# A change to a kernel

A Trainium2 kernel in raw Bass. Each change is traced through the code before it is run; then its result is given, and at the end why.

## The inputs

From the reference program:

~~~python
kernel_name = 'mk_adj_ffn_d4_adj_r2_65ee2d'
~~~

The reference program's inputs, by name, type and shape:

~~~text
x: float32 [16, 512, 128]
adj: float32 [512, 512]
L0_gnn_Wg0: float32 [128, 128]
L0_gnn_bg0: float32 [128]
L0_gnn_Wg1: float32 [128, 128]
L0_gnn_bg1: float32 [128]
L0_gnn_Wih: float32 [4, 512, 128]
L0_gnn_Whh: float32 [4, 512, 128]
L0_gnn_bih: float32 [4, 512]
L0_gnn_bhh: float32 [4, 512]
L0_ffn_Wg: float32 [8, 128]
L0_ffn_bg: float32 [8]
L0_ffn_W1: float32 [8, 512, 128]
L0_ffn_b1: float32 [8, 512]
L0_ffn_W2: float32 [8, 128, 512]
L0_ffn_b2: float32 [8, 128]
L1_gnn_alpha_train: float32 [512]
L1_gnn_w: float32 [128, 128]
L1_gnn_d: float32 [128]
L1_gnn_fc_in_w: float32 [128, 128]
L1_gnn_fc_in_b: float32 [128]
L1_ffn_Wr: float32 [128, 8]
L1_ffn_br: float32 [8]
L1_ffn_W1: float32 [8, 128, 256]
L1_ffn_b1: float32 [8, 256]
L1_ffn_W2: float32 [8, 256, 128]
L1_ffn_b2: float32 [8, 128]
L1_ffn_gamma: float32 [128]
L1_ffn_beta: float32 [128]
L2_gnn_W1: float32 [128, 128]
L2_gnn_b1: float32 [128]
L2_gnn_W2: float32 [128, 128]
L2_gnn_b2: float32 [128]
L2_ffn_Wg: float32 [128, 8]
L2_ffn_bg: float32 [8]
L2_ffn_bias: float32 [8]
L2_ffn_W1: float32 [8, 128, 256]
L2_ffn_b1: float32 [8, 256]
L2_ffn_W2: float32 [8, 256, 128]
L2_ffn_b2: float32 [8, 128]
L3_gnn_W_lin: float32 [128, 128]
L3_gnn_W_val: float32 [128, 128]
L3_gnn_a: float32 [4, 32]
L3_gnn_W_out: float32 [128, 128]
L3_gnn_src: int32 [256]
L3_gnn_dst: int32 [256]
L3_ffn_gamma: float32 [128]
L3_ffn_beta: float32 [128]
L3_ffn_Wr: float32 [128, 8]
L3_ffn_br: float32 [8]
L3_ffn_W1: float32 [8, 128, 256]
L3_ffn_b1: float32 [8, 256]
L3_ffn_W2: float32 [8, 256, 128]
L3_ffn_b2: float32 [8, 128]
~~~

## The kernel

This version passes the check below. Parts that the changes do not touch are left out, as marked.

~~~python
import math
from contextlib import ExitStack
import concourse.bass as bass
import numpy as np
from concourse import mybir
F32 = mybir.dt.float32
BF16 = mybir.dt.bfloat16
ALU = mybir.AluOpType
ACT = mybir.ActivationFunctionType
AX = mybir.AxisListType
P = 128
N = 512
NB = N // P
ds = bass.ds
# ... lines 15 to 26 left out
                def _(sp):
                    for s in self.held:
                        sp.sem_clear(s)
        self.stack.close()
class Count:
    def __init__(self):
        self.n = 0
    def next(self):
        self.n += 1
        return self.n
    def restart(self):
        self.n = 0
def constants(nc, sb, C):
    C.ident = sb("ident", [P, P])
    C.ones = sb("ones", [P, P])
    C.zero = sb("zero", [P, 1])
    C.lneps = sb("lneps", [P, 1])
    with Signals(nc) as signal:
        made = signal("const_made")
        with nc.Block() as block:
            @block.gpsimd
            def _(pool):
                nc.gpsimd.memset(C.ident[:, :], 0.0).then_inc(made, 1)
                nc.gpsimd.memset(C.ones[:, :], 1.0).then_inc(made, 1)
                nc.gpsimd.memset(C.zero[:, :], 0.0).then_inc(made, 1)
                nc.gpsimd.memset(C.lneps[:, :], 1e-5).then_inc(made, 1)
                pool.wait_ge(made, 4)
                nc.gpsimd.affine_select(out=C.ident[:, :], in_=C.ident[:, :], compare_op=ALU.not_equal, fill=1.0,
                                        base=0, pattern=[[-1, P]], channel_multiplier=1).then_inc(made, 1)
def tridiagonalize(nc, C, adj_d, adjT_d, V, G, ER, DR):
# ... lines 57 to 59 left out
    with ExitStack() as ctx:
        def sb(name, shape, dt=F32):
            return ctx.enter_context(nc.sbuf_tensor("h_" + name, shape, dt))
        signal = ctx.enter_context(Signals(nc))
        def sem(name):
            return signal("h_" + name)
# ... lines 66 to 88 left out
        parts = [sb("parts%d" % m, [P, NB, N], BF16) for m in range(3)]
# ... lines 90 to 105 left out
        loaded, made, ch = sem("loaded"), sem("masks_made"), sem("chain")
# ... lines 107 to 136 left out
            def _(sp):
                sp.dma_start(A[:, :, 0:N], adj_d).then_inc(loaded, 16)
                sp.dma_start(AT[:, :, :], adjT_d).then_inc(loaded, 16)
# ... lines 140 to 156 left out
            def _(act):
                act.wait_ge(root_in, 1)
                act.sem_clear(root_in)
                nc.scalar.activation(root[:, :], deg[:, :], ACT.Sqrt).then_inc(root_out, 1)
                act.wait_ge(row_out, 1)
                act.sem_clear(row_out)
                nc.scalar.activation(rowS[:, :], bcast[:, :], ACT.Copy).then_inc(row_sb, 1)
                split_parts(act, 0)
            @block.tensor
            def _(pe):
                pe.wait_ge(diag_in, 1)
                pe.sem_clear(diag_in)
                nc.tensor.matmul(bcast[:, :], C.ones[:, :], diag[:, :, :].rearrange("p b m -> p (b m)"),
                                 start=True, stop=True).then_inc(row_out, 1)
# ... lines 171 to 232 left out
        for ph in range(NB):
            L, c0 = NB - ph, ph * P
            live = slice(ph, NB)
            with nc.Block() as block:
                @block.vector
                def _(dve):
# ... lines 239 to 241 left out
                    for panel in range(ph * P // PW, (ph + 1) * P // PW):
                        done = Count()
                        for j in range(PW):
                            J, q = 2 * j, j % 2
                            xm = XM[:, q, live, :]
                            first, x, below = xm[:, :, FIRST], xm[:, :, XC], xm[:, :, BELOW]
# ... lines 248 to 452 left out
            def _(pe):
                pe.wait_ge(diag_in, 1)
                pe.sem_clear(diag_in)
                nc.tensor.matmul(bcast[:, :], C.ones[:, :], diag[:, :, :].rearrange("p b m -> p (b m)"), start=True,
                                 stop=True).then_inc(row_out, 1)
def eigenvectors(nc, C, G, ER, DR, V, U, UT, dbg=None):
# ... lines 459 to 463 left out
    with ExitStack() as zctx:
        Z = zctx.enter_context(nc.sbuf_tensor("e_Z", [P, NB, N], F32))
        with ExitStack() as ctx:
            def sb(name, shape, dt=F32):
                return ctx.enter_context(nc.sbuf_tensor("e_" + name, shape, dt))
            signal = ctx.enter_context(Signals(nc))
            def sem(name):
                return signal("e_" + name)
            made, ch, root_in, root_out = sem("made"), sem("chain"), sem("root_in"), sem("root_out")
            D, E2, ES = sb("D", [P, N]), sb("E2", [P, N]), sb("ES", [P, N])
# ... lines 474 to 477 left out
            X, u, CNT = sb("X", [P, W]), sb("u", [P, 2, W]), sb("CNT", [P, W])
# ... lines 479 to 481 left out
            PB = [sb("PB%d" % b, [P, CH + 2, 2, W]) for b in range(2)]
# ... lines 483 to 578 left out
            with nc.Block() as block:
                @block.vector
                def _(dve):
# ... lines 582 to 589 left out
                    def count_below(done):
# ... lines 591 to 596 left out
                        with dve.Fori(0, HALF // CH // 2) as pair:
                            done = Count()
                            for b in range(2):
                                B, S = PB[b], scal[b]
# ... lines 601 to 643 left out
                        both = PB[0][:, 0:2, :, :].rearrange("p k h w -> p k (h w)")
# ... lines 645 to 897 left out
                def _(act):
                    act.wait_ge(root_in, 1)
                    nc.scalar.activation(LO[:, :], LO[:, :], ACT.Sqrt).then_inc(root_out, 1)
                    act.wait_ge(root_in, 2)
                    nc.scalar.activation(t1[:, :], t1[:, :], ACT.Sqrt).then_inc(root_out, 1)
# ... lines 903 to 1039 left out
        with ExitStack() as ctx:
            def sb(name, shape, dt=F32):
                return ctx.enter_context(nc.sbuf_tensor("q_" + name, shape, dt))
            signal = ctx.enter_context(Signals(nc))
            def sem(name):
                return signal("q_" + name)
# ... lines 1046 to 1049 left out
            pw, pwT, XT = sb("pw", [P, 2, NB, P]), sb("pwT", [P, 2, NB, P]), sb("XT", [P, 2, NB, P])
# ... lines 1051 to 1055 left out
                def _(pool):
                    nc.gpsimd.affine_select(out=up[:, :], in_=C.ones[:, :], compare_op=ALU.is_gt, fill=0.0, base=0,
                                            pattern=[[1, P]], channel_multiplier=-1).then_inc(made, 1)
                    nc.gpsimd.affine_select(out=lw[:, :], in_=C.ones[:, :], compare_op=ALU.is_gt, fill=0.0, base=0,
                                            pattern=[[-1, P]], channel_multiplier=1).then_inc(made, 1)
# ... lines 1061 to 1149 left out
B, S, D, T = 16, 512, 128, 64
E = 8
# ... lines 1152 to 1154 left out
def load(nc, C, pairs, name="x"):
    with Signals(nc) as signal:
        done = signal(name + "_weights_in")
        with nc.Block() as block:
            @block.sync
            def _(sp):
                for dst, src in pairs:
                    sp.dma_start(dst, src).then_inc(done, 16)
                sp.wait_ge(done, 16 * len(pairs))
                sp.sem_clear(done)
def statistics(nc, C, signal, src, mean, rstd, name, pairs=()):
    with ExitStack() as ctx:
# ... lines 1167 to 1171 left out
        ch, var_in, sd_out = signal(name + "_ln_chain"), signal(name + "_ln_var"), signal(name + "_ln_sd_out")
        weights_in = signal(name + "_weights_in")
# ... lines 1174 to 1176 left out
                def _(sp):
                    for dst, dram in pairs:
                        sp.dma_start(dst, dram).then_inc(weights_in, 16)
                    sp.wait_ge(weights_in, 16 * len(pairs))
# ... lines 1181 to 1221 left out
            def _(act):
                act.wait_ge(var_in, 1)
                act.sem_clear(var_in)
                nc.scalar.activation(sd[:, :], v[:, :], ACT.Sqrt).then_inc(sd_out, 1)
def normalize(nc, dve, ch, done, dst, X, mean, rstd, tile0, n):
    for k in range(n):
        ins = nc.vector.tensor_scalar(dst[:, k, :], X[:, ds(tile0 + k, 1), :].rearrange("p o d -> p (o d)"),
                                      mean[:, ds(tile0 + k, 1)], rstd[:, ds(tile0 + k, 1)], ALU.subtract, ALU.mult)
    return ins
def top2(nc, dve, ch, done, LG, RI, n, rows, W, want_exp):
    V_ = nc.vector
# ... lines 1233 to 1254 left out
    V_.tensor_reduce(r, o2, AX.X, ALU.max).then_inc(ch, 1)
# ... lines 1256 to 1273 left out
def all_experts(nc, C, signal, X, XT, W1, W2, b1, b2, CB, name, F, func):
    NU, UC = E * F // 256, 2
    GT = 4
    with ExitStack() as bctx:
        def sb(nm, shape, dt=F32):
            return bctx.enter_context(nc.sbuf_tensor(f"{name}_{nm}", shape, dt))
        def sem(nm):
            return signal(f"{name}_{nm}")
        CG, CT = sb("CG", [P, GT * E]), sb("CT", [E, S])
        hs = sb("hs", [P, 2, UC, S])
        ACC = sb("ACC", [P, GT, D])
        hp = bctx.enter_context(nc.psum_tensor(f"{name}_hp", [P, 2, UC, S], F32))
        yp = bctx.enter_context(nc.psum_tensor(f"{name}_yp", [P, 2, GT, D], F32))
        cp = bctx.enter_context(nc.psum_tensor(f"{name}_cp", [E, S], F32))
        bp = bctx.enter_context(nc.psum_tensor(f"{name}_bp", [P, GT, D], F32))
        cg_full, cp_full, ct_full, bp_full = sem("cg_full"), sem("cp_full"), sem("ct_full"), sem("bp_full")
        h_full, hs_full, y_full, y_free = sem("h_full"), sem("hs_full"), sem("y_full"), sem("y_free")
        ch2, warm = sem("ch2"), sem("warm")
        with nc.Block() as block:
            @block.tensor
            def _(pe):
                pe.sem_inc(y_free, 2)
                with pe.Fori(0, B) as g:
                    rows_t = XT[:, ds(g, 1), :].rearrange("p o s -> p (o s)")
                    def up(u):
                        for c in range(UC):
                            col = (u * UC + c) * P
                            nc.tensor.matmul(hp[:, u % 2, c, :], W1[:, col // F, col % F:col % F + P], rows_t,
                                             start=True, stop=True).then_inc(h_full, 1)
                    def down(u):
                        pe.wait_ge(y_free, 1)
                        pe.sem_inc(y_free, -1)
                        pe.wait_ge(hs_full, UC)
                        pe.sem_inc(hs_full, -UC)
# ... lines 1308 to 1311 left out
                        ins.then_inc(y_full, 1)
                    up(0)
                    for u in range(NU):
                        if u + 1 < NU:
                            up(u + 1)
                        if u == 0:
                            pe.wait_ge(cg_full, 1)
                            pe.sem_inc(cg_full, -1)
                            for k in range(GT):
                                ins = nc.tensor.transpose(cp[:, k * P:(k + 1) * P], CG[:, k * E:(k + 1) * E], C.ident[:, :])
                            ins.then_inc(cp_full, 1)
                        down(u)
                        if u == 0:
                            pe.wait_ge(ct_full, 1)
                            pe.sem_inc(ct_full, -1)
                            for k in range(GT):
                                ins = nc.tensor.matmul(bp[:, k, :], CT[:, k * P:(k + 1) * P], b2[:, :], start=True, stop=True)
                            ins.then_inc(bp_full, 1)
            @block.scalar
            def _(act):
                nc.scalar.activation(CT[:, 0:1], b2[:, 0:1], func).then_inc(warm, 1)
                act.wait_ge(warm, 1)
                with act.Fori(0, B) as g:
                    for u in range(NU):
                        for c in range(UC):
                            act.wait_ge(h_full, 1)
                            act.sem_inc(h_full, -1)
                            nc.scalar.activation(hs[:, u % 2, c, :], hp[:, u % 2, c, :], func,
                                                 bias=b1[:, u * UC + c:u * UC + c + 1]).then_inc(hs_full, 1)
                        if u == 0:
                            act.wait_ge(cp_full, 1)
                            act.sem_inc(cp_full, -1)
                            nc.scalar.copy(CT[:, :], cp[:, :]).then_inc(ct_full, 1)
            @block.vector
            def _(dve):
                V_ = nc.vector
                with dve.Fori(0, B) as g:
                    done = Count()
                    V_.tensor_copy(CG[:, :], CB[:, ds(g * GT, GT), :].rearrange("p a b -> p (a b)")).then_inc(ch2, 1)
                    dve.wait_ge(ch2, done.next())
                    dve.sem_inc(cg_full, 1)
                    dve.wait_ge(bp_full, 1)
                    dve.sem_inc(bp_full, -1)
                    V_.tensor_copy(ACC[:, :, :], bp[:, :, :]).then_inc(ch2, 1)
                    dve.wait_ge(ch2, done.next())
                    for u in range(NU):
                        e = u * UC * P // F
                        dve.wait_ge(y_full, 1)
                        dve.sem_inc(y_full, -1)
                        for k in range(GT):
                            ins = V_.scalar_tensor_tensor(ACC[:, k, :], yp[:, u % 2, k, :], CG[:, k * E + e:k * E + e + 1],
                                                          ACC[:, k, :], ALU.mult, ALU.add)
                            if k == GT - 1:
                                ins.then_inc(ch2, 1)
                                dve.wait_ge(ch2, done.next())
                        dve.sem_inc(y_free, 1)
                    xs = X[:, ds(g * GT, GT), :].rearrange("p a b -> p (a b)")
                    V_.tensor_tensor(xs, xs, flat(ACC[:, :, :]), ALU.add).then_inc(ch2, 1)
# ... lines 1370 to 1485 stand in the diff
        def sb(nm, shape, dt=F32):
            return ctx.enter_context(nc.sbuf_tensor(f"{name}_{nm}", shape, dt))
# ... lines 1488 to 1495 stand in the diff
        br = sb("br", [P, E])
        br2 = sb("br2", [P, E])
        RI = sb("RI", [P, E])
        XT = sb("XT", [P, B, S])
        mean, rstd = sb("mean", [P, T]), sb("rstd", [P, T])
        XG = sb("XG", [P, 2, GT, D])
# ... lines 1502 to 1509 stand in the diff
            gm, bt = sb("gm", [P, D]), sb("bt", [P, D])
            pairs += [(gm[:, :], w["gamma"].partition_broadcast(P)), (bt[:, :], w["beta"].partition_broadcast(P))]
        if post:
            YB = sb("YB", [P, T, D])
        statistics(nc, C, signal, X, mean, rstd, name, pairs)
        with ExitStack() as actx:
            LG = actx.enter_context(nc.sbuf_tensor(f"{name}_LG", [P, T, E], F32))
            tp = actx.enter_context(nc.psum_tensor(f"{name}_tp", [P, 2, S], F32))
            lp = actx.enter_context(nc.psum_tensor(f"{name}_lp", [P, T * E], F32))
            xg_full, xg_free = [sem(f"xg_full{b}") for b in range(2)], [sem(f"xg_free{b}") for b in range(2)]
            tp_full, xt_full = [sem(f"tp_full{b}") for b in range(2)], [sem(f"xt_full{b}") for b in range(2)]
            ch, lg_full = sem("ch"), sem("lg_full")
            with nc.Block() as block:
                @block.vector
                def _(dve):
                    V_ = nc.vector
                    with dve.Fori(0, B // 2) as i:
                        done = Count()
                        for b in range(2):
                            dve.wait_ge(xg_free[b], 1)
                            dve.sem_inc(xg_free[b], -1)
                            ins = normalize(nc, dve, ch, done, XG[:, b], X, mean, rstd, (i * 2 + b) * GT, GT)
                            if affine:
                                ins.then_inc(ch, 1)
                                dve.wait_ge(ch, done.next())
                                V_.tensor_tensor(XG[:, b], XG[:, b], gm[:, :].unsqueeze(1).broadcast_to([P, GT, D]), ALU.mult).then_inc(ch, 1)
                                dve.wait_ge(ch, done.next())
                                ins = V_.tensor_tensor(XG[:, b], XG[:, b], bt[:, :].unsqueeze(1).broadcast_to([P, GT, D]), ALU.add)
# ... lines 1538 to 1540 left out
                    if not by_batch:
# ... lines 1542 to 1546 left out
                def _(pe):
                    for b in range(2):
                        pe.sem_inc(xg_free[b], 1)
                    with pe.Fori(0, B // 2) as i:
                        for b in range(2):
                            pe.wait_ge(xg_full[b], 1)
                            pe.sem_inc(xg_full[b], -1)
                            for k in range(GT):
                                ins = nc.tensor.transpose(tp[:, b, k * P:(k + 1) * P], XG[:, b, k, :], C.ident[:, :])
                            ins.then_inc(tp_full[b], 1)
                        if not by_batch:
                            for b in range(2):
                                pe.wait_ge(xt_full[b], 1)
                                pe.sem_inc(xt_full[b], -1)
                                for k in range(GT):
                                    ins = nc.tensor.matmul(lp[:, ds((i * 2 + b) * GT * E + k * E, E)], xts[:, b, k * P:(k + 1) * P],
# ... lines 1563 to 1565 left out
                def _(act):
                    with act.Fori(0, B // 2) as i:
                        for b in range(2):
                            act.wait_ge(tp_full[b], 1)
                            act.sem_inc(tp_full[b], -1)
                            ins = nc.scalar.copy(XT[:, ds(i * 2 + b, 1), :].rearrange("p o s -> p (o s)"), tp[:, b, :])
                            ins.then_inc(xg_free[b], 1)
                            if not by_batch:
                                nc.scalar.copy(xts[:, b, :], tp[:, b, :]).then_inc(xt_full[b], 1)
            with ExitStack() as rctx:
                rows, n = (B, 1) if by_batch else (P, T)
                def rs(nm, shape):
                    return rctx.enter_context(nc.sbuf_tensor(f"{name}_{nm}", shape, F32))
                tiles = {k: rs("r_" + k, [P, T]) for k in ("m", "d", "r", "w1")}
                tiles |= {k: rs("r_" + k, [P, T, E]) for k in ("o1", "o2", "l2")}
                W = {k: t[0:rows, 0:n] for k, t in tiles.items() if k in ("m", "d", "r", "w1")}
                W |= {k: tiles[k][0:rows, 0:n, :] for k in ("o1", "o2", "l2")}
                exp_in, exp_out = sem("exp_in"), sem("exp_out")
                made = sem("ri_made")
                if by_batch:
                    XM = rs("XM", [P, B])
                    lb = rs("lb", [B, 1, E])
                    rw, ex = rs("rw", [B, 1, E]), rs("ex", [B, 1, E])
# ... lines 1589 to 1595 stand in the diff
                    W["cb"] = CB[:, :, :]
                with nc.Block() as block:
                    @block.gpsimd
                    def _(pool):
                        nc.gpsimd.iota(RI[:, :], pattern=[[-1, E]], base=E, channel_multiplier=0,
                                       allow_small_or_imprecise_dtypes=True).then_inc(made, 1)
                        if by_batch:
                            nc.gpsimd.memset(bdm[:, :, :], 0.0).then_inc(made, 1)
                            pool.wait_ge(made, 2)
                            nc.gpsimd.affine_select(out=bdm[:, :, :], in_=bdm[:, :, :], compare_op=ALU.not_equal, fill=1.0,
                                                    base=0, pattern=[[-1, B], [0, E]], channel_multiplier=1).then_inc(made, 1)
                    @block.scalar
                    def _(act):
                        for _ in range(2 if by_batch else 0):
                            act.wait_ge(exp_in, 1)
                            act.sem_clear(exp_in)
                            nc.scalar.activation(ex[:, 0, :], ex[:, 0, :], ACT.Exp).then_inc(exp_out, 1)
                        act.wait_ge(exp_in, 1)
                        act.sem_clear(exp_in)
                        nc.scalar.activation(W["d"], W["w1"], ACT.Exp).then_inc(exp_out, 1)
                    if by_batch:
                        @block.tensor
                        def _(pe):
                            pe.wait_ge(b_in, 1)
                            pe.sem_clear(b_in)
                            nc.tensor.matmul(pb[0:B, 0:E], XM[:, :], Wr[:, :], start=True, stop=True).then_inc(b_out, 1)
                            pe.wait_ge(b_in, 1)
                            pe.sem_clear(b_in)
# ... lines 1624 to 1631 stand in the diff
                        done = Count()
                        dve.wait_ge(made, 3 if by_batch else 1)
                        def want_exp():
                            dve.sem_inc(exp_in, 1)
                            dve.wait_ge(exp_out, 1)
                            dve.sem_clear(exp_out)
                        if not by_batch:
                            brb = br[:, :].unsqueeze(1).broadcast_to([P, T, E])
                            V_.tensor_tensor(LG[:, :, :], LG[:, :, :], brb, ALU.add).then_inc(ch, 1)
                            dve.wait_ge(ch, done.next())
                            if "br2" in w:
                                V_.tensor_tensor(LG[:, :, :], LG[:, :, :],
                                                      br2[:, :].unsqueeze(1).broadcast_to([P, T, E]), ALU.add).then_inc(ch, 1)
                                dve.wait_ge(ch, done.next())
                            top2(nc, dve, ch, done, LG[:, :, :], RI, T, P, W, want_exp)
                        else:
                            CAP = float(-(-(B * S * 5) // (4 * E)))
                            def softmax(dst, x):
                                V_.tensor_reduce(c1[:, 0:1], x, AX.X, ALU.max).then_inc(ch, 1)
# ... lines 1651 to 1654 left out
                                V_.tensor_reduce(c1[:, 1:2], ex[:, 0, :], AX.X, ALU.add).then_inc(ch, 1)
# ... lines 1656 to 1658 left out
                                V_.tensor_scalar(dst, ex[:, 0, :], c1[:, 2:3], None, ALU.mult).then_inc(ch, 1)
                                dve.wait_ge(ch, done.next())
                            V_.tensor_reduce(XM[:, :], XT[:, :, :], AX.X, ALU.add).then_inc(ch, 1)
# ... lines 1662 to 1665 left out
                            dve.wait_ge(b_out, 1)
                            dve.sem_clear(b_out)
                            V_.tensor_tensor(lb[:, 0, :], pb[0:B, 0:E], br[0:B, :], ALU.add).then_inc(ch, 1)
# ... lines 1669 to 1671 left out
                            dve.wait_ge(b_out, 1)
                            dve.sem_clear(b_out)
                            V_.tensor_scalar(lb[:, 0, :], pb[0:B, 0:E], float(S), None, ALU.mult).then_inc(ch, 1)
# ... lines 1675 to 1677 left out
                            V_.reciprocal(ex[:, 0, :], lb[:, 0, :]).then_inc(ch, 1)
                            dve.wait_ge(ch, done.next())
                            V_.tensor_scalar(ex[:, 0, :], ex[:, 0, :], CAP, None, ALU.mult).then_inc(ch, 1)
                            dve.wait_ge(ch, done.next())
                            V_.tensor_tensor(rw[:, 0, :], rw[:, 0, :], ex[:, 0, :], ALU.mult).then_inc(ch, 1)
                            dve.wait_ge(ch, done.next())
                            softmax(lb[:, 0, :], rw[:, 0, :])
                            top2(nc, dve, ch, done, lb[:, :, :], RI, 1, B, W, want_exp)
                            for c, o in enumerate(("o1", "o2")):
# ... lines 1687 to 1709 stand in the diff
            statistics(nc, C, signal, YB, mean, rstd, name + "_post")
            with ExitStack() as pctx:
                ch3 = sem("ch3")
                with nc.Block() as block:
                    @block.vector
                    def _(dve):
                        V_ = nc.vector
                        with dve.Fori(0, B // 4) as i:
                            done = Count()
                            for b in range(4):
                                g, xg = i * 4 + b, XG[:, b % 2]
                                if b >= 2:
                                    dve.wait_ge(ch3, added[b - 2])
                                normalize(nc, dve, ch3, done, xg, YB, mean, rstd, g * GT, GT).then_inc(ch3, 1)
                                dve.wait_ge(ch3, done.next())
                                V_.tensor_tensor(xg, xg, gm[:, :].unsqueeze(1).broadcast_to([P, GT, D]), ALU.mult).then_inc(ch3, 1)
                                dve.wait_ge(ch3, done.next())
                                V_.tensor_tensor(xg, xg, bt[:, :].unsqueeze(1).broadcast_to([P, GT, D]), ALU.add).then_inc(ch3, 1)
                                dve.wait_ge(ch3, done.next())
                                xs = X[:, ds(g * GT, GT), :].rearrange("p a b -> p (a b)")
# ... lines 1730 to 1733 left out
GT = 4
def diffusion_lstm(nc, C, X, w, adjT_d, name="g0"):
    with ExitStack() as ctx:
        def sb(nm, shape, dt=F32):
            return ctx.enter_context(nc.sbuf_tensor(f"{name}_{nm}", shape, dt))
        signal = ctx.enter_context(Signals(nc))
        def sem(nm):
            return signal(f"{name}_{nm}")
        AT = sb("AT", [P, NB, N])
        W0, W1 = sb("W0", [P, D]), sb("W1", [P, D])
        b0, b1 = sb("b0", [1, D]), sb("b1", [P, D])
        Wih, Whh = sb("Wih", [P, 4, 4 * D]), sb("Whh", [P, 4, 4 * D])
        bih, bhh = sb("bih", [P, 16]), sb("bhh", [P, 16])
        mean, rstd = sb("mean", [P, T]), sb("rstd", [P, T])
        rsum = sb("rsum", [1, N])
        statistics(nc, C, signal, X, mean, rstd, name, [(AT[:, :, :], adjT_d), (W0[:, :], w["W0"]), (W1[:, :], w["W1"]),
                  (b0[:, :], w["b0"].partition_broadcast(1)), (b1[:, :], w["b1"].partition_broadcast(P)),
                  (Wih[:, :, :], w["Wih"]), (Whh[:, :, :], w["Whh"]), (bih[:, :], w["bih"]), (bhh[:, :], w["bhh"])])
        XG = sb("XG", [P, 2 * GT, D])
        G, H1, Y1 = sb("G", [P, 2, S]), sb("H1", [P, 2, S]), sb("Y1", [P, 2, S])
        HL = sb("HL", [P, 2, S])
        HH, CC = sb("HH", [P, S]), sb("CC", [P, S])
        gt, tc, ig = sb("gt", [P, 4, S]), sb("tc", [P, S]), sb("ig", [P, S])
        PAB = ctx.enter_context(nc.psum_tensor(f"{name}_PAB", [P, 4, S], F32))
        PA, PB = PAB[:, 0:2, :], PAB[:, 2:4, :]
        PG = ctx.enter_context(nc.psum_tensor(f"{name}_PG", [P, 4, S], F32))
        ch = sem("ch")
        with nc.Block() as block:
            @block.tensor
            def _(pe):
                for s in range(NB):
                    ins = nc.tensor.matmul(PA[0:1, 0, :], C.ones[:, 0:1], AT[:, s, :], start=(s == 0), stop=(s == NB - 1))
                ins.then_inc(ch, 1)
            @block.vector
            def _(dve):
                dve.wait_ge(ch, 1)
                dve.sem_clear(ch)
                done = Count()
                nc.vector.tensor_copy(rsum[:, :], PA[0:1, 0, :]).then_inc(ch, 1)
                dve.wait_ge(ch, done.next())
                nc.vector.tensor_tensor(bih[:, :], bih[:, :], bhh[:, :], ALU.add).then_inc(ch, 1)
                dve.wait_ge(ch, done.next())
                dve.sem_clear(ch)
                done.restart()
# ... lines 1778 to 1782 left out
        out_made, x_done, warm = sem("out_made"), sem("x_done"), sem("warm")
# ... lines 1784 to 1792 left out
        with nc.Block() as block:
            @block.vector
            def _(dve):
                V_ = nc.vector
                with dve.Fori(0, B // 2) as i:
                    done = Count()
                    normalize(nc, dve, ch, done, XG, X, mean, rstd, i * 2 * GT, 2 * GT).then_inc(xg_full, 1)
                    for bb in range(2):
                        dve.wait_ge(y_made, 1)
                        dve.sem_inc(y_made, -1)
                        V_.tensor_tensor(Y1[:, bb, :].rearrange("p (a b) -> p a b", b=D),
                                         PA[:, bb, :].rearrange("p (a b) -> p a b", b=D),
                                         b1[:, :].unsqueeze(1).broadcast_to([P, NB, D]), ALU.add).then_inc(y1_full, 1)
                    for p, t, n, bb in steps:
# ... lines 1807 to 1821 left out
                        dst, o, c = HH[:, 0:n], gt[:, 3, 0:n], tc[:, 0:n]
                        if t == p - 1:
                            dst = windows(p, p - 1, bb)
# ... lines 1825 to 1923 left out
def ode(nc, C, X, w, adj_d, name="g1"):
    STEPS, STRIDE = 8, 3
    with ExitStack() as ctx:
        def sb(nm, shape, dt=F32):
            return ctx.enter_context(nc.sbuf_tensor(f"{name}_{nm}", shape, dt))
        signal = ctx.enter_context(Signals(nc))
        def sem(nm):
            return signal(f"{name}_{nm}")
# ... lines 1932 to 1936 left out
        R = sb("R", [P, STEPS + 1, D])
# ... lines 1938 to 1941 left out
        mean, rstd = sb("mean", [P, T]), sb("rstd", [P, T])
        statistics(nc, C, signal, X, mean, rstd, name, [(L1[:, :, :], adj_d), (al[:, :], w["alpha"]), (wT[:, :], w["wT"]), (dd[:, :], w["d"]), (fcT[:, :], w["fcT"]),
                  (fc[:, :], w["fc"]), (fbC[:, :], w["bC"])])
        XG = sb("XG", [P, 2, GT, D])
# ... lines 1946 to 1948 left out
        TY = ctx.enter_context(nc.psum_tensor(f"{name}_TY", [P, 3, N], F32))
        PR = ctx.enter_context(nc.psum_tensor(f"{name}_PR", [P, N], F32))
        ch, sg = sem("ch"), sem("sg")
# ... lines 1952 to 1955 left out
        with nc.Block() as block:
            @block.scalar
            def _(act):
                nc.scalar.activation(al[:, :], al[:, :], ACT.Sigmoid).then_inc(sg, 1)
                for out, made, full in ((L1T, l1t_out, l1t_in), (L2T, l2t_out, l2t_in), (L3T, l3t_out, l3t_in), (L3, l3_out, l3_in),
                                        (L6T, l6t_out, l6t_in)):
                    for b in range(NB):
                        act.wait_ge(made, b + 1)
                        nc.scalar.copy(out[:, b, :], Q[:, b, :]).then_inc(full, 1)
            @block.vector
            def _(dve):
# ... lines 1967 to 1990 left out
                for k in range(STEPS + 1):
                    src = TY[:, :, :].rearrange("p a n -> p (a n)")[:, (STEPS - k - 1) * D:(STEPS - k) * D] if k < STEPS else fcT[:, :]
# ... lines 1993 to 2100 left out
            def _(act):
                for g in range(B):
                    for j in range(3):
                        act.wait_ge(ty_out, 3 * g + j + 1)
                        nc.scalar.copy(YT[:, g % 2, j, :], TY[:, j, :]).then_inc(y_in, 1)
# ... lines 2106 to 2140 left out
def spectral(nc, C, X, w, name="g2"):
    with ExitStack() as ctx:
        def sb(nm, shape, dt=F32):
            return ctx.enter_context(nc.sbuf_tensor(f"{name}_{nm}", shape, dt))
        signal = ctx.enter_context(Signals(nc))
        def sem(nm):
            return signal(f"{name}_{nm}")
        U, UT = C.U, C.UT
        W1, W2, b1, b2 = sb("W1", [P, D]), sb("W2", [P, D]), sb("b1", [P, 1]), sb("b2", [P, D])
        mean, rstd = sb("mean", [P, T]), sb("rstd", [P, T])
        statistics(nc, C, signal, X, mean, rstd, name, [(W1[:, :], w["W1"]), (W2[:, :], w["W2"]), (b1[:, :], w["b1"]), (b2[:, :], w["b2"].partition_broadcast(P))])
        GB = 4
        XG = sb("XG", [P, GB * GT, D])
# ... lines 2154 to 2159 left out
        ch = sem("ch")
        x_full, ag_made, ag_full, h_made, h_full, o_made, o_full = (sem(k) for k in ("x_full", "ag_made", "ag_full", "h_made", "h_full", "o_made", "o_full"))
        y_made, y_free, warm, po_free = sem("y_made"), sem("y_free"), sem("warm"), sem("po_free")
# ... lines 2163 to 2232 left out
def attention(nc, C, X, w, adj_d, name="g3"):
    NE, EB, HD, HW = 256, 2, 4, 32
    BH = B * HD
    with ExitStack() as ctx:
        def sb(nm, shape, dt=F32):
            return ctx.enter_context(nc.sbuf_tensor(f"{name}_{nm}", shape, dt))
        signal = ctx.enter_context(Signals(nc))
        def sem(nm):
            return signal(f"{name}_{nm}")
# ... lines 2242 to 2246 left out
        mean, rstd = sb("mean", [P, T]), sb("rstd", [P, T])
# ... lines 2248 to 2260 left out
        ch, made, pe_ok, ln_ok = sem("ch"), sem("made"), sem("pe_ok"), sem("ln_ok")
        XG = sb("XG", [P, 2, GT, D])
# ... lines 2263 to 2271 left out
                def _(pool):
                    for t, pat, cm in ((node, [[P, NB]], 1), (pos, [[1, N]], 0), (eid, [[P, EB]], 1)):
                        nc.gpsimd.iota(t[:, :], pattern=pat, base=0, channel_multiplier=cm, allow_small_or_imprecise_dtypes=True).then_inc(made, 1)
# ... lines 2275 to 2326 left out
                def _(act):
                    act.wait_ge(ln_ok, 1)
                    nc.scalar.activation(lna[:, :], a0[:, :], ACT.Ln, bias=tiny[:, 0:1]).then_inc(ln_ok, 1)
                @block.tensor
                def _(pe):
                    pe.wait_ge(pe_ok, 1)
                    for e in range(EB):
                        for r in range(NB):
                            nc.tensor.matmul(PR[:, e, :], OS[:, r, e * P:(e + 1) * P], A[:, r, :], start=(r == 0), stop=(r == NB - 1))
                    for e in range(EB):
                        for f in range(EB):
                            ins = nc.tensor.transpose(PX[:, 0, f * NE + e * P:f * NE + (e + 1) * P], NX[:, 0, e, f * P:(f + 1) * P], C.ident[:, :])
                    ins.then_inc(made, 1)
# ... lines 2340 to 2472 left out
                def _(act):
                    act.wait_ge(e_ok, 1)
                    nc.scalar.activation(EE[:, :, :], EE[:, :, :], ACT.Exp).then_inc(e_ok, 1)
# ... lines 2476 to 2515 left out
                def _(act):
                    with act.Fori(0, B // 2) as i:
                        for b in range(2):
                            act.wait_ge(yt_made, 1)
                            act.sem_inc(yt_made, -1)
                            nc.scalar.copy(YT[:, b, :], PY[:, b, :]).then_inc(yt_full, 1)
def program(nc, d, out):
# ... lines 2523 to 2525 left out
    with ExitStack() as ctx:
        def sb(name, shape, dt=F32):
            return ctx.enter_context(nc.sbuf_tensor(name, shape, dt))
        constants(nc, sb, C)
        C.U, C.UT = sb("U", [P, NB, N]), sb("UT", [P, NB, N])
# ... lines 2531 to 2535 left out
        X = sb("X", [P, T, D])
# ... lines 2537 to 2548 left out
            def _(sp):
                sp.dma_start(out, X[:, :, :]).then_inc(stored, 16)
                sp.wait_ge(stored, 16)
def blocks(a):
    return np.ascontiguousarray(a.reshape(a.shape[0] // 128, 128, -1).transpose(1, 0, 2))
def expert_arrays(W1, b1, W2, b2):
    e, d, f = W1.shape
    return dict(W1=np.ascontiguousarray(W1.transpose(1, 0, 2)),
                W2=np.ascontiguousarray(W2.reshape(e * f // 128, 128, d).transpose(1, 0, 2)),
                b1=np.ascontiguousarray(b1.reshape(e * f // 128, 128).T), b2=np.ascontiguousarray(b2))
# ... lines 2559 to 2600 left out
~~~

## The check

Each version is built for the chip and then run in the instruction-level simulator with its race detector on. The run must end, and the outputs must be finite and agree with the reference within bounds. A version can fail by a data race, a semaphore race, a deadlock, NaN or inf, wrong values, a read of memory that it has not written, or a refusal by the build. The simulator fills memory that was never written with NaN and refuses most reads of bytes that still belong to an earlier tile. The race detector takes semaphore waits and drains, with what follows from them, as order. Queue order serves between TensorE's matmuls and transposes, except in the row-tile case below; on another engine it does not order a compute instruction's write after an earlier compute instruction's read, whatever the distance. It also counts as data races, when nothing orders them, two engines on one PSUM bank and 32-partition quadrant, reads included; two matmuls from different row tiles of one tiling mode into one bank and quadrant; and two Pool instructions in which different Q7 cores both read or both write the same 16 partitions, the cores being counted from each operand's start partition. A wait on an engine's compute instruction covers its earlier compute instructions. Most reads of SBUF or PSUM bytes last written under another tensor's name are refused, padding included.

## Change 1, to the kernel above

~~~diff
--- before.py
+++ after.py
@@ -1370,116 +1370,82 @@
                     dve.wait_ge(ch2, done.next())
                     dve.sem_clear(ch2)
                     done.restart()
-def chosen_experts(nc, C, signal, X, XT, XG, mean, rstd, W1, W2, b1, b2, CB, chosen, share, YB, name, F, func):
-    GT, FC = 4, F // P
+def chosen_experts(nc, C, signal, X, XT, XG, mean, rstd, w, b2, CBT, BS, index, share, YB, name, F, func):
+    GT, FC, BUF = 4, F // P, 3
     with ExitStack() as bctx:
         def sb(nm, shape, dt=F32):
             return bctx.enter_context(nc.sbuf_tensor(f"{name}_{nm}", shape, dt))
         def sem(nm):
             return signal(f"{name}_{nm}")
-        pick = sb("pick", [P, 2, E])
-        S1, S2 = sb("S1", [P, 2, 2, F]), sb("S2", [P, 2, 2, F])
-        bs = sb("bs", [P, 2, 2, FC])
-        CG, CT, wt = sb("CG", [P, E]), sb("CT", [E, P]), sb("wt", [P, 2])
+        S1, S2 = sb("S1", [P, BUF, 2, F]), sb("S2", [P, BUF, 2, F])
+        warmed = sb("warmed", [P, 1])
         hs = sb("hs", [P, 2, FC, S])
-        ACC = sb("ACC", [P, GT, D])
+        ACC = sb("ACC", [P, 2, GT, D])
         hp = bctx.enter_context(nc.psum_tensor(f"{name}_hp", [P, 2, FC, S], F32))
         yp = bctx.enter_context(nc.psum_tensor(f"{name}_yp", [P, 2, GT, D], F32))
-        cp = bctx.enter_context(nc.psum_tensor(f"{name}_cp", [E, P], F32))
-        bp = bctx.enter_context(nc.psum_tensor(f"{name}_bp", [P, D], F32))
-        picked, cg_full, cp_full, ct_full, bp_full = sem("picked"), sem("cg_full"), sem("cp_full"), sem("ct_full"), sem("bp_full")
-        h_full, hs_full, y_full = sem("h_full"), sem("hs_full"), sem("y_full")
+        bp = bctx.enter_context(nc.psum_tensor(f"{name}_bp", [P, 2, N], F32))
+        weights_in = [sem(f"weights_in{k}") for k in range(BUF)]
+        bp_full, h_full, hs_full, y_full, y_free = sem("bp_full"), sem("h_full"), sem("hs_full"), sem("y_full"), sem("y_free")
         ch2, warm = sem("ch2"), sem("warm")
         with nc.Block() as block:
+            @block.sync
+            def _(sp):
+                for g in range(B):
+                    k = g % BUF
+                    if g >= BUF:
+                        sp.wait_ge(y_full, 2 * (g - BUF) + 2)
+                    for c in range(2):
+                        e = sp.value_load(index[0:1, c, g:g + 1], min_val=0, max_val=E - 1)
+                        sp.dma_start(S1[:, k, c, :], w["W1"][:, ds(e, 1), :].rearrange("p o f -> p (o f)")).then_inc(weights_in[k], 16)
+                        sp.dma_start(S2[:, k, c, :], w["W2"][:, ds(e * FC, FC), :].rearrange("p f d -> p (f d)")).then_inc(weights_in[k], 16)
             @block.tensor
             def _(pe):
-                with pe.Fori(0, B // 2) as i:
-                    for b in range(2):
-                        rows_t = XT[:, ds(i * 2 + b, 1), :].rearrange("p o s -> p (o s)")
-                        pe.wait_ge(picked, 1)
-                        pe.sem_inc(picked, -1)
-                        for c in range(2):
+                for g in range(B):
+                    k, a = g % BUF, g % 2
+                    pe.wait_ge(weights_in[k], 64 * (g // BUF + 1))
+                    for c in range(2):
+                        for f in range(FC):
+                            nc.tensor.matmul(hp[:, c, f, :], S1[:, k, c, f * P:(f + 1) * P], XT[:, g, :], start=True,
+                                             stop=True).then_inc(h_full, 1)
+                    if g >= 2:
+                        pe.wait_ge(y_free, 3 * (g - 2) + 1)
+                    nc.tensor.matmul(bp[:, a, 0:D], CBT[:, g:g + 1].broadcast_to([E, P]), b2[:, :], start=True, stop=True).then_inc(bp_full, 1)
+                    for c in range(2):
+                        pe.wait_ge(hs_full, FC * (2 * g + c + 1))
+                        if g > 0:
+                            pe.wait_ge(y_free, 3 * (g - 1) + 2 + c)
+                        for t in range(GT):
                             for f in range(FC):
-                                nc.tensor.matmul(hp[:, c, f, :], S1[:, b, c, f * P:(f + 1) * P], rows_t,
-                                                 start=True, stop=True).then_inc(h_full, 1)
-                        pe.wait_ge(cg_full, 1)
-                        pe.sem_inc(cg_full, -1)
-                        nc.tensor.transpose(cp[:, :], CG[:, :], C.ident[:, :]).then_inc(cp_full, 1)
-                        for c in range(2):
-                            pe.wait_ge(hs_full, FC)
-                            pe.sem_inc(hs_full, -FC)
-                            for k in range(GT):
-                                for f in range(FC):
-                                    ins = nc.tensor.matmul(yp[:, c, k, :], hs[:, c, f, k * P:(k + 1) * P],
-                                                           S2[:, b, c, f * P:(f + 1) * P], start=(f == 0), stop=(f == FC - 1))
-                            ins.then_inc(y_full, 1)
-                            if c == 0:
-                                pe.wait_ge(ct_full, 1)
-                                pe.sem_inc(ct_full, -1)
-                                nc.tensor.matmul(bp[:, :], CT[:, :], b2[:, :], start=True, stop=True).then_inc(bp_full, 1)
+                                ins = nc.tensor.matmul(yp[:, c, t, :], hs[:, c, f, t * P:(t + 1) * P], S2[:, k, c, f * P:(f + 1) * P],
+                                                       start=(f == 0), stop=(f == FC - 1))
+                        ins.then_inc(y_full, 1)
             @block.scalar
             def _(act):
-                nc.scalar.activation(CT[:, 0:1], b2[:, 0:1], func).then_inc(warm, 1)
+                nc.scalar.activation(warmed[:, :], C.zero[:, :], func).then_inc(warm, 1)
                 act.wait_ge(warm, 1)
-                with act.Fori(0, B // 2) as i:
-                    for b in range(2):
-                        for c in range(2):
-                            for f in range(FC):
-                                act.wait_ge(h_full, 1)
-                                act.sem_inc(h_full, -1)
-                                nc.scalar.activation(hs[:, c, f, :], hp[:, c, f, :], func,
-                                                     bias=bs[:, b, c, f:f + 1]).then_inc(hs_full, 1)
-                            if c == 0:
-                                act.wait_ge(cp_full, 1)
-                                act.sem_inc(cp_full, -1)
-                                nc.scalar.copy(CT[:, :], cp[:, :]).then_inc(ct_full, 1)
+                for g in range(B):
+                    for c in range(2):
+                        for f in range(FC):
+                            act.wait_ge(h_full, 2 * FC * g + FC * c + f + 1)
+                            if g > 0:
+                                act.wait_ge(y_full, 2 * (g - 1) + c + 1)
+                            nc.scalar.activation(hs[:, c, f, :], hp[:, c, f, :], func, bias=BS[:, c, g, f:f + 1]).then_inc(hs_full, 1)
             @block.vector
             def _(dve):
                 V_ = nc.vector
-                W1f, W2f = W1, W2[:, :, :].rearrange("p (e f) d -> p e (f d)", e=E)
-                b1f = b1[:, :].rearrange("p (e f) -> p e f", e=E)
-                def pick_weights(done, g, buf):
-                    V_.tensor_copy(pick[:, :, :], chosen[:, :, ds(g, 1), :].rearrange("p c o e -> p c (o e)")).then_inc(ch2, 1)
+                done = Count()
+                for g in range(B):
+                    a = g % 2
+                    normalize(nc, dve, ch2, done, XG[:, a], X, mean, rstd, g * GT, GT).then_inc(ch2, 1)
                     dve.wait_ge(ch2, done.next())
-                    parts = [(dst[:, buf, c], src, pick[:, c]) for c in range(2) for dst, src in ((S1, W1f), (S2, W2f), (bs, b1f))]
-                    for e in range(E):
-                        for n, (dst, src, one) in enumerate(parts):
-                            if e == 0:
-                                ins = V_.tensor_scalar(dst, src[:, e, :], one[:, e:e + 1], None, ALU.mult)
-                            else:
-                                dve.wait_ge(ch2, made[n])
-                                ins = V_.scalar_tensor_tensor(dst, src[:, e, :], one[:, e:e + 1], dst, ALU.mult, ALU.add)
-                            ins.then_inc(ch2, 1)
-                            made = ([] if (e, n) == (0, 0) else made)
-                            made = made[:n] + [done.next()] + made[n + 1:]
-                    dve.wait_ge(ch2, done.n)
-                    dve.sem_inc(picked, 1)
-                first = Count()
-                pick_weights(first, 0, 0)
-                dve.sem_clear(ch2)
-                with dve.Fori(0, B // 2) as i:
-                    done = Count()
-                    for b in range(2):
-                        g = i * 2 + b
-                        V_.tensor_copy(CG[:, :], CB[:, ds(g, 1), :].rearrange("p a b -> p (a b)")).then_inc(ch2, 1)
-                        done.next()
-                        V_.tensor_copy(wt[:, :], share[:, :, ds(g, 1)].rearrange("p c o -> p (c o)")).then_inc(ch2, 1)
-                        dve.wait_ge(ch2, done.next())
-                        dve.sem_inc(cg_full, 1)
-                        pick_weights(done, g + 1, 1 - b)
-                        normalize(nc, dve, ch2, done, XG[:, 0], X, mean, rstd, g * GT, GT).then_inc(ch2, 1)
-                        dve.wait_ge(ch2, done.next())
-                        dve.wait_ge(bp_full, 1)
-                        dve.sem_inc(bp_full, -1)
-                        V_.tensor_tensor(ACC[:, :, :], XG[:, 0], bp[:, :].unsqueeze(1).broadcast_to([P, GT, D]), ALU.add).then_inc(ch2, 1)
-                        dve.wait_ge(ch2, done.next())
-                        for c in range(2):
-                            dve.wait_ge(y_full, 1)
-                            dve.sem_inc(y_full, -1)
-                            out = ACC[:, :, :] if c == 0 else YB[:, ds(g * GT, GT), :]
-                            V_.scalar_tensor_tensor(out, yp[:, c, :, :], wt[:, c:c + 1], ACC[:, :, :], ALU.mult, ALU.add).then_inc(ch2, 1)
-                            dve.wait_ge(ch2, done.next())
-                    dve.sem_clear(ch2)
+                    dve.wait_ge(bp_full, g + 1)
+                    V_.tensor_tensor(ACC[:, a], XG[:, a], bp[:, a, 0:D].unsqueeze(1).broadcast_to([P, GT, D]), ALU.add).then_inc(y_free, 1)
+                    dve.wait_ge(y_free, 3 * g + 1)
+                    for c in range(2):
+                        dve.wait_ge(y_full, 2 * g + c + 1)
+                        out = ACC[:, a] if c == 0 else YB[:, g * GT:(g + 1) * GT, :]
+                        V_.scalar_tensor_tensor(out, yp[:, c, :, :], share[:, c, g:g + 1], ACC[:, a], ALU.mult, ALU.add).then_inc(y_free, 1)
+                        dve.wait_ge(y_free, 3 * g + 2 + c)
 def experts(nc, C, X, w, name, F, func, by_batch=False, affine=False, post=False):
     GT = 4
     with ExitStack() as ctx:
@@ -1488,8 +1454,9 @@
         signal = ctx.enter_context(Signals(nc))
         def sem(nm):
             return signal(f"{name}_{nm}")
-        W1 = sb("W1", [P, E, F])
-        W2 = sb("W2", [P, E * F // P, D])
+        if not by_batch:
+            W1 = sb("W1", [P, E, F])
+            W2 = sb("W2", [P, E * F // P, D])
         b1 = sb("b1", [P, E * F // P])
         b2 = sb("b2", [E, D])
         Wr = sb("Wr", [P, E])
@@ -1502,8 +1469,12 @@
         xts = sb("xts", [P, 2, S])
         CB = sb("CB", [P, T, E])
         if by_batch:
-            chosen, share = sb("chosen", [P, 2, B + 2, E]), sb("share", [P, 2, B])
-        pairs = [(W1[:, :, :], w["W1"]), (W2[:, :, :], w["W2"]), (b1[:, :], w["b1"]), (b2[:, :], w["b2"]),
+            FC = F // P
+            chosen, share = sb("chosen", [P, 2, B, E]), sb("share", [P, 2, B])
+            index, CBT = sb("index", [P, 2, B], mybir.dt.int32), sb("CBT", [E, B])
+            BS, pickb, place = sb("BS", [P, 2, B, FC]), sb("pickb", [P, 2, B, E * FC]), sb("place", [P, 2, B])
+        pairs = ([] if by_batch else [(W1[:, :, :], w["W1"]), (W2[:, :, :], w["W2"])]) + [
+            (b1[:, :], w["b1"]), (b2[:, :], w["b2"]),
                  (Wr[:, :], w["Wr"]), (br[:, :], w["br"].partition_broadcast(P))]
         pairs.append((br2[:, :], w["br2"].partition_broadcast(P)) if "br2" in w else (br2[:, :], w["br"].partition_broadcast(P)))
         if affine or post:
@@ -1589,7 +1560,8 @@
                     c1 = rs("c1", [B, 4])
                     cbb = rs("cbb", [B, 1, E])
                     bd, bdm = rs("bd", [B, 2, B, E]), rs("bdm", [B, B, E])
-                    pb = rctx.enter_context(nc.psum_tensor(f"{name}_pb", [P, 2 * P], F32))
+                    pb = rctx.enter_context(nc.psum_tensor(f"{name}_pb", [P, N], F32))
+                    pc8 = rctx.enter_context(nc.psum_tensor(f"{name}_pc8", [P, N], F32))
                     b_in, b_out = sem("b_in"), sem("b_out")
                     W["cb"] = cbb[:, :, :]
                 else:
@@ -1624,8 +1596,9 @@
                             nc.tensor.matmul(pb[0:B, 0:E], C.ones[0:B, 0:B], rw[:, 0, :], start=True, stop=True).then_inc(b_out, 1)
                             pe.wait_ge(b_in, 1)
                             pe.sem_clear(b_in)
-                            nc.tensor.matmul(pb[:, :], C.ones[0:B, :], bd[:, :, :, :].rearrange("p c a b -> p (c a b)"),
+                            nc.tensor.matmul(pb[:, 0:2 * P], C.ones[0:B, :], bd[:, :, :, :].rearrange("p c a b -> p (c a b)"),
                                              start=True, stop=True).then_inc(b_out, 1)
+                            nc.tensor.transpose(pc8[0:E, 0:B], cbb[:, 0, :], C.ident[0:B, 0:B]).then_inc(b_out, 1)
                     @block.vector
                     def _(dve):
                         V_ = nc.vector
@@ -1687,23 +1660,34 @@
                                 V_.tensor_tensor(bd[:, c], bdm[:, :, :], W[o].broadcast_to([B, B, E]), ALU.mult).then_inc(ch, 1)
                                 dve.wait_ge(ch, done.next())
                             dve.sem_inc(b_in, 1)
-                            dve.wait_ge(b_out, 1)
+                            dve.wait_ge(b_out, 2)
                             dve.sem_clear(b_out)
-                            both = pb[:, :].rearrange("p (c b e) -> p c b e", c=2, e=E)
-                            V_.memset(chosen[:, :, B:, :], 0.0).then_inc(ch, 1)
-                            dve.wait_ge(ch, done.next())
-                            V_.tensor_scalar(chosen[:, :, 0:B, :], both, 0.0, None, ALU.is_gt).then_inc(ch, 1)
+                            both = pb[:, 0:2 * P].rearrange("p (c b e) -> p c b e", c=2, e=E)
+                            V_.tensor_copy(CBT[:, :], pc8[0:E, 0:B]).then_inc(ch, 1)
+                            done.next()
+                            V_.tensor_scalar(chosen[:, :, :, :], both, 0.0, None, ALU.is_gt).then_inc(ch, 1)
                             dve.wait_ge(ch, done.next())
                             V_.tensor_reduce(share[:, :, :], both, AX.X, ALU.add).then_inc(ch, 1)
-                            dve.wait_ge(ch, done.next())
-                            V_.tensor_copy(CB[:, 0:B, :], both[:, 0]).then_inc(ch, 1)
-                            dve.wait_ge(ch, done.next())
-                            V_.tensor_tensor(CB[:, 0:B, :], CB[:, 0:B, :], both[:, 1], ALU.add).then_inc(ch, 1)
-                            dve.wait_ge(ch, done.next())
+                            done.next()
+                            for c in range(2):
+                                V_.tensor_tensor(pickb[:, c, :, 0:E].rearrange("p b e -> p b e"), chosen[:, c],
+                                                 RI[:, :].unsqueeze(1).broadcast_to([P, B, E]), ALU.mult).then_inc(ch, 1)
+                                dve.wait_ge(ch, done.next())
+                                V_.tensor_reduce(place[:, c, :], pickb[:, c, :, 0:E], AX.X, ALU.add).then_inc(ch, 1)
+                                dve.wait_ge(ch, done.next())
+                            V_.tensor_scalar(index[:, :, :], place[:, :, :], -1.0, float(E), ALU.mult, ALU.add).then_inc(ch, 1)
+                            done.next()
+                            for c in range(2):
+                                for f in range(FC):
+                                    V_.tensor_tensor(pickb[:, c, :, f * E:(f + 1) * E], chosen[:, c],
+                                                     b1[:, f::FC].unsqueeze(1).broadcast_to([P, B, E]), ALU.mult).then_inc(ch, 1)
+                                    dve.wait_ge(ch, done.next())
+                                    V_.tensor_reduce(BS[:, c, :, f], pickb[:, c, :, f * E:(f + 1) * E], AX.X, ALU.add).then_inc(ch, 1)
+                                    dve.wait_ge(ch, done.next())
                         dve.sem_clear(ch)
                         done.restart()
         if by_batch:
-            chosen_experts(nc, C, signal, X, XT, XG, mean, rstd, W1, W2, b1, b2, CB, chosen, share, YB, name, F, func)
+            chosen_experts(nc, C, signal, X, XT, XG, mean, rstd, w, b2, CBT, BS, index, share, YB, name, F, func)
         else:
             all_experts(nc, C, signal, X, XT, W1, W2, b1, b2, CB, name, F, func)
         if post:
~~~

### Trace

1. Inventory, in the diff's order.
 - `chosen_experts` body: gathered tiles `pick`, `bs`, `CG`, `CT`, `wt` and PSUM `cp` go. `S1`, `S2` get three slots, `ACC` two, `bp` becomes `[P, 2, N]`. New semaphores are `weights_in[0..2]` and `y_free`. A new SP program loads weights by a runtime index.
 - PE, ACT and DVE programs: static loops over `B` = 16 with monotonic waits.
 - `experts`: `W1`, `W2` are allocated and loaded only when not `by_batch`. New tiles: `index` (int32), `CBT`, `BS`, `pickb`, `place`. `chosen` loses two rows.
 - Router: `pb` widens to `[P, N]`; new `pc8`, a PE transpose, and DVE code for index and bias. The rebuild of `CB` goes.

2. PSUM space. `hp` is `[P, 2, FC, 512]` fp32, so 2·FC banks; `yp` is 2 banks and `bp` 2. The removed layout had 2·FC + 2 + 1 + 1, the same total. The router holds `tp` 2, `lp` 1, `pb` 1 and `pc8` 1, which makes 5. In SBUF, `W1` and `W2` leave, `S1`/`S2` grow by half and `ACC` by 2 KiB. With FC = 2 the removal is 16 KiB and the growth under 10 KiB.

3. SP loads. At g = 0, 1, 2 the slots are fresh. At g = 3, k = 0, `sp.wait_ge(y_full, 2)`: do all reads of slot 0 precede it? `y_full` rises on the last matmul of each c, so 2 means both c of g = 0. The Trainium skill's TensorE page says matmuls complete in program order, so the up matmuls on `S1` are over as well. At g = 15, k = 0 the wait is 2·12+2 = 26, the end of g = 12, which was the previous user. Slot reuse is ordered.

4. `weights_in[k]`: four DMAs of 16 give 64 per trip, and PE waits `64 * (g // BUF + 1)`. Can increments of a later trip fill an earlier count? Trip g+3 is issued only after `y_full` of g, which follows PE's wait for g. At most one trip per semaphore is in flight, and its full 64 is awaited, as the skill's DMA page requires. The last value on slot 0 is 6·64 = 384, at g = 15.

5. Runtime index. `RI` comes from `iota` with base E and step -1, so `RI[e]` = 8-e. `place` is the sum of chosen·RI = 8-e, and `index` = -place+8 = e, from 0 to 7, exact in int32. `index[0:1, c, g:g+1]` is one element. `w["W1"]` is `[128, E, F]` by `expert_arrays`, so `ds(e, 1)` gives expert e. `W2` is `[128, E*FC, 128]`, so `ds(e * FC, FC)` gives rows e·FC on. Both match the tiles' F columns. `index` is written in the router's block and read in a later one, and the DVE instruction is covered by later waits on `ch`. Whether 32 `value_load` calls exhaust SP registers cannot be seen; the Trainium skill does not say. No printed line shows a limit.

6. PE against ACT on `hp` and `hs`. Does PE at g = 1 overwrite `hp` that ACT still reads? At g = 0, c = 1 PE waits `hs_full` ≥ FC·2, which is every activation of g = 0, before the up matmuls of g = 1. ACT rewrites `hs[:, c]` at g = 1 after `y_full` ≥ c+1, the matmuls that read it. At g = 15, c = 1 it waits 30, the end of g = 14. Each `hp[:, c, f]` is one bank, so PE on one f and ACT on another do not meet.

7. `yp` and `bp`. `y_free` gets three DVE increments per g: the bias add, c = 0, c = 1. PE at g = 1 waits 2 before `yp[:, 0]` and 3 before `yp[:, 1]`: exactly the readers at g = 0. At g = 2, `bp[:, 0]` waits for 1, the add of g = 0. At g = 15 the waits are 40 for `bp` and 44, 45 for `yp`, matching 3·13+1 and 3·14+2+c. Banks are separate for each a and each c.

8. Deadlock. PE g = 0 needs only weights and ACT. ACT g = 0 needs only `h_full`. DVE g = 0 needs `bp_full` 1 and `y_full` 1, 2, all produced before PE asks for `y_free` 2. PE g = 1 issues its up matmuls before that wait, and ACT needs `y_full` 1, 2, already given. SP g = 3 needs 2. Nothing circular appears.

9. DVE chain. `normalize` writes `XG[:, a]` in four instructions and the wait on the last covers them. Its earlier reader, the add at g-2, was awaited by `3 * g + 1`. The in-place `ACC[:, a]` steps are each awaited, and the `YB` write reads `ACC` and is awaited too. Each instruction has only one PSUM tensor, and `share[:, c, g:g+1]` is a `[P, 1]` scalar.

10. Bias matmul: `CBT[:, g:g+1].broadcast_to([E, P])` is stationary with K = 8 and step 0, and b2 is `[E, D]`. The output is 128 by 128, each row the sum of gate times b2. A repeated source column stays within one partition, as the SBUF page asks.

11. `CBT`'s source. `cbb` is `[B, 1, E]`, set as `W["cb"]`; the lines of `top2` that write it are left out. In the other branch `W["cb"]` is `CB`, which `all_experts` reads as gates, so the same helper fills gates here. PE reads it after the third `b_in`, raised after awaited `bd` instructions that follow `top2` on DVE, so those waits cover it. The transpose is `[16, 8]` to `pc8[0:8, 0:16]` with a 16 by 16 identity. DVE now waits `b_out` 2, both increments, and then clears.

12. `pickb`. Columns 0:E are written, awaited, reduced and awaited before the f = 0 bias product rewrites them. `b1[:, f::FC]` picks columns e·FC+f, matching `expert_arrays`, 8 elements. `BS[:, c, :, f]` receives `[P, B]`. All of `BS` is written before ACT reads `BS[:, c, g, f:f + 1]`. The unwaited `CBT`, `share` and `index` writes precede the final awaited reduce.

13. Leftovers. The old `picked`, `cg_full`, `cp_full` and `ct_full` waits vanish with their increments. `CB` is no longer read on this path. `warmed` is written only. Semaphores left above zero are cleared by `for s in self.held`.

14. Forecast: no printed line leaves an access open. The riskiest new one is the runtime-indexed DMA into a reused `S1` slot, closed by `sp.wait_ge(y_full, 2 * (g - BUF) + 2)`. The remaining doubt is a build refusal over `value_load` or its registers, so a pass is expected.

Verdict before the run: it passes the check (chance of passing: 80 in 100).

### Result

The version passed the check. It also gave the right result on a Trainium2 chip.

## Why change 1 passed

A near version failed with a data race:

~~~text
RaceCondition: Single-core race (core 0)
WRITE(f1_S2) without proper synchronization with prior op READ(f1_S2) which is PE instruction #18978, but this WRITE is only synchronized with PE instructions through #18970. The current op is SDMA packets on HWDGE queue of SP (qSPDynamicHW) engines 0,1,2,3,4,5,6,7,8,9,10,11,12,13,14,15 (#46 on engine 0).
Prior Instruction I-57024 :  PE Matmult out=[dt.float32@f1_yp_set+384:[[1024, 128], [1, 128]]] in=[dt.float32@f1_S2_set:[[1536, 128], [1, 128]], dt.float32@f1_hs_set+384:[[2048, 128], [1, 128]]] start_tensor_calc=True stop_tensor_calc=False tile_size=(128, 128) tile_position=(0, 0) 
[cut]
~~~

From that version to this one:

~~~diff
--- before.py
+++ after.py
@@ -1385,5 +1385,5 @@
         yp = bctx.enter_context(nc.psum_tensor(f"{name}_yp", [P, 2, GT, D], F32))
         bp = bctx.enter_context(nc.psum_tensor(f"{name}_bp", [P, 2, N], F32))
-        weights_in, weights_used = [sem(f"weights_in{k}") for k in range(BUF)], sem("weights_used")
+        weights_in = [sem(f"weights_in{k}") for k in range(BUF)]
         bp_full, h_full, hs_full, y_full, y_free = sem("bp_full"), sem("h_full"), sem("hs_full"), sem("y_full"), sem("y_free")
         ch2, warm = sem("ch2"), sem("warm")
@@ -1394,5 +1394,5 @@
                     k = g % BUF
                     if g >= BUF:
-                        sp.wait_ge(weights_used, g - BUF + 1)
+                        sp.wait_ge(y_full, 2 * (g - BUF) + 2)
                     for c in range(2):
                         e = sp.value_load(index[0:1, c, g:g + 1], min_val=0, max_val=E - 1)
@@ -1420,5 +1420,4 @@
                                                        start=(f == 0), stop=(f == FC - 1))
                         ins.then_inc(y_full, 1)
-                    pe.sem_inc(weights_used, 1)
             @block.scalar
             def _(act):
~~~

The fragile place is the reuse of a weight slot: SP's DMA for trip g overwrites `S1[:, k, c, :]` and `S2[:, k, c, :]`, which the matmuls of trip g - 3 read. `sp.wait_ge(y_full, 2 * (g - BUF) + 2)` keeps it right. `y_full` is raised by `ins.then_inc(y_full, 1)`, attached to the last matmul of each c, so it fires on completion. The TensorE page says that matmuls complete in program order, so the earlier reads of both tiles are covered too.

The near version waited on `weights_used`, raised by a bare `pe.sem_inc(weights_used, 1)` after the loops. The PSUM page gives the rule: the sequencer waits only for earlier instructions to be dispatched, so such an increment can fire while matmuls are in flight. The message fits: the write to `f1_S2` was ordered with PE only through #18970, while #18978, 8 later, still read it. That matmul reads `f1_S2_set` at offset 0 and writes `f1_yp_set+384`, which makes it slot 0, c = 0, t = 3, f = 0. The writing trip is not named; it is likely a later load of slot 0.

The other reuses in `chosen_experts` also wait on increments attached to engine instructions: `hs_full`, `y_full` and `y_free`.

The trace in hindsight. Step 3 decided it: it asked about slot reuse, noted that `y_full` rises on the last matmul of each c, and used in-order completion of matmuls. It did not contrast this with a bare `pe.sem_inc`, which is what the near version shows to fail. Recounted: 2·12+2 = 26, 6·64 = 384, the `y_free` waits 40, 44 and 45, and 8 PSUM banks with FC = 2, which the message's strides give. Step 5 left open whether 32 `value_load` calls fit; the build and both runs settle that for this kernel. Step 11 inferred that the left-out lines of `top2` fill `cbb`; the right result supports it.

To carry over. When DMA loads begin to overwrite buffers that matmuls read, check that the semaphore freeing the slot is raised by the last reading matmul or a later one, or behind a wait or drain that covers that matmul, and not by a bare `sem_inc` on the PE queue with no covering wait or drain before it, which marks dispatch and not completion.
